# A change to a kernel

A Trainium2 kernel in Tile for eight cores. Each change is traced through the code before it is run; then its result is given, and at the end why.

## The inputs

From the reference program:

~~~python
kernel_name = 'mk_prb_d1_jaxref_r8_0a79ff'
_drawn_inputs = setup_float32
def setup_float32(seed: int=0):
    np.random.seed(seed)
    _w = jnp.asarray
    def _L0_attn_setup():
        import jax, jax.numpy as jnp
        import numpy as np
        D_MODEL = 128
        N_HEADS = 16
        D_HEAD = 64
        LAMBDA_INIT = 0.8
        key = jax.random.key(0)
        ks = jax.random.split(key, 6)
        B, S = (2, 256)
        std = 0.02
        x = jax.random.normal(ks[0], (B, S, D_MODEL), dtype=jnp.float32)
        Wq = jax.random.normal(ks[1], (D_MODEL, 2 * N_HEADS * D_HEAD), dtype=jnp.float32) * std
        Wk = jax.random.normal(ks[2], (D_MODEL, 2 * N_HEADS * D_HEAD), dtype=jnp.float32) * std
        Wv = jax.random.normal(ks[3], (D_MODEL, 2 * N_HEADS * D_HEAD), dtype=jnp.float32) * std
        Wo = jax.random.normal(ks[4], (N_HEADS * D_HEAD, D_MODEL), dtype=jnp.float32) * std
        lq1 = jnp.zeros((D_HEAD,), dtype=jnp.float32)
        lk1 = jnp.zeros((D_HEAD,), dtype=jnp.float32)
        lq2 = jnp.zeros((D_HEAD,), dtype=jnp.float32)
        lk2 = jnp.zeros((D_HEAD,), dtype=jnp.float32)
        return {'x': x, 'Wq': Wq, 'Wk': Wk, 'Wv': Wv, 'Wo': Wo, 'lq1': lq1, 'lk1': lk1, 'lq2': lq2, 'lk2': lk2}
    _L0_attn_in = _L0_attn_setup()
    def _L0_ffn_setup():
        import jax, jax.numpy as jnp
        import numpy as np
        T, Z, D_DIM = (8, 256, 128)
        N_EXP, P_SLOT, H = (64, 32, 128)
        LN_EPS = 1e-05
        key = jax.random.key(0)
        k = jax.random.split(key, 5)
        s = 0.02
        return {'x': jax.random.normal(k[0], (T, Z, D_DIM), dtype=jnp.float32), 'phi_w': jax.random.normal(k[1], (N_EXP * P_SLOT, D_DIM), dtype=jnp.float32) * s, 'phi_b': jax.random.normal(k[2], (N_EXP * P_SLOT,), dtype=jnp.float32) * s, 'expert_w': jax.random.normal(k[3], (N_EXP, D_DIM, H), dtype=jnp.float32) * s, 'expert_b': jax.random.normal(k[4], (N_EXP, H), dtype=jnp.float32) * s}
    _L0_ffn_in = _L0_ffn_setup()
    _d = {'L0_attn_x': _L0_attn_in['x'], 'L0_attn_Wq': _L0_attn_in['Wq'], 'L0_attn_Wk': _L0_attn_in['Wk'], 'L0_attn_Wv': _L0_attn_in['Wv'], 'L0_attn_Wo': _L0_attn_in['Wo'], 'L0_attn_lq1': _L0_attn_in['lq1'], 'L0_attn_lk1': _L0_attn_in['lk1'], 'L0_attn_lq2': _L0_attn_in['lq2'], 'L0_attn_lk2': _L0_attn_in['lk2'], 'L0_ffn_phi_w': _L0_ffn_in['phi_w'], 'L0_ffn_phi_b': _L0_ffn_in['phi_b'], 'L0_ffn_expert_w': _L0_ffn_in['expert_w'], 'L0_ffn_expert_b': _L0_ffn_in['expert_b']}
    _x0 = _d['L0_attn_x']
    _d['L0_attn_x'] = jax.random.normal(jax.random.fold_in(jax.random.key(0), 1), (16, 256, 128), dtype=_x0.dtype)
    del _x0
    return _d
def setup_float32(seed=0):
    import zlib
    import numpy as np
    out = dict(_drawn_inputs(seed))
    spreads = {'L0_attn_lq1': (0.0, 2.0),
     'L0_attn_lk1': (0.0, 2.0),
     'L0_attn_lq2': (0.0, 0.8),
     'L0_attn_lk2': (0.0, 0.8)}
    factors = {'L0_attn_Wq': 8.0,
     'L0_attn_Wk': 8.0,
     'L0_attn_Wv': 8.0,
     'L0_attn_Wo': 8.0,
     'L0_ffn_phi_b': 64.0,
     'L0_ffn_phi_w': 8.0,
     'L0_ffn_expert_w': 8.0,
     'L0_ffn_expert_b': 55.394}
    for name, (base, spread) in spreads.items():
        noise = np.random.default_rng([zlib.crc32(name.encode()), seed]).standard_normal(out[name].shape)
        drawn = base * np.exp(spread * noise) if base else spread * noise
        out[name] = jnp.asarray(drawn.astype(out[name].dtype))
    for name, factor in factors.items():
        out[name] = (out[name] * factor).astype(out[name].dtype)
    return out
def setup_inputs():
    return {k: jnp.asarray(v).astype(jnp.bfloat16) for k, v in setup_float32(0).items()}
~~~

## The kernel

This version passes the check below. Parts that the changes do not touch are left out, as marked.

~~~python
import concourse.bass as bass
import concourse.tile as tile
from concourse import mybir
ALL = ("core_a", "core_b", "hbm")
GROUPS = [list(range(8))]
F32 = mybir.dt.float32
# ... lines 7 to 12 stand in the diff
        "L0_ffn_expert_w": (ALL, None, None),
        "L0_ffn_expert_b": (ALL, None),
    }
def kernel(tc, ins, outs):
    nc = tc.nc
    x_in = ins["L0_attn_x"]
    out = outs[0]
    from contextlib import ExitStack
    with ExitStack() as es:
        cst = es.enter_context(tc.sbuf_pool(name="cst", bufs=1))
        big = es.enter_context(tc.sbuf_pool(name="big", bufs=1))
        pp = es.enter_context(tc.sbuf_pool(name="pp", bufs=4))
        slow = es.enter_context(tc.sbuf_pool(name="slow", bufs=1))
        ps_sc = es.enter_context(tc.psum_pool(name="ps_sc", bufs=2))
        ps_mm = es.enter_context(tc.psum_pool(name="ps_mm", bufs=3))
        ps_pv = es.enter_context(tc.psum_pool(name="ps_pv", bufs=1))
        def mm_tile(shape, dt, name):
            return ps_mm.tile(shape, dt, name=name, tag="mm")
        def pv_tile(shape, dt, name):
            return ps_pv.tile(shape, dt, name=name, tag="pv")
# ... lines 33 to 50 stand in the diff
        nc.sync.dma_start(out=wo_sb[:], in_=ins["L0_attn_Wo"][:, :].rearrange("(c k) d -> k c d", k=128))
        ew_sb = big.tile([128, 8, 128], BF16, name="ew_sb")
# ... lines 53 to 120 stand in the diff
                ca += 0.093
            eng = force or ("act" if load["act"] + ca <= load["dve"] + cd else "dve")
            if eng == "act":
                load["act"] += ca
                if scale is None:
                    nc.scalar.copy(out=dst, in_=src)
                else:
                    nc.scalar.activation(dst, src, ACTF.Copy, scale=scale)
            else:
                load["dve"] += cd
                if scale is None:
                    nc.vector.tensor_copy(out=dst, in_=src)
                else:
# ... lines 134 to 144 stand in the diff
            evac(v_sb[:, i, 8 * q:8 * q + 8, 0:64], vps[:].rearrange("t (h d) -> t h d", d=64), 512,
                 scale=OUT_SCALE if q < 2 else nlam[:])
        phiT = big.tile([128, 2048], BF16, name="phiT")
        phib = cst.tile([128, 16], F32, name="phib")
        def phi_t(g):
# ... lines 150 to 158 left out
        eT = big.tile([128, 16, 512], BF16, name="eT")
        sums = {}
        def logits(c):
            lg = mm_tile([128, 512], F32, "lg")
# ... lines 163 to 165 left out
        def add_sums():
            sums["ps"] = mm_tile([128, 512], F32, "sums_ps")
            for c in range(16):
                r = slice(64 * (c % 2), 64 * (c % 2) + 64)
                nc.tensor.matmul(sums["ps"][r, :], lhsT=selc[:, c // 2, :], rhs=eT[:, c, :], start=(c < 2), stop=(c >= 14),
                                 skip_group_check=True)
            evac(ssb[:], sums["ps"][:], 512)
        rc = cst.tile([128, 512], BF16, name="rc")
# ... lines 174 to 187 stand in the diff
                nc.tensor.matmul(rc_ps[:, 128 * i:128 * i + 128], lhsT=rrep[:, i, :, :].rearrange("z a p -> z (a p)"),
                                 rhs=ident[:], start=True, stop=True)
            evac(rc[:], rc_ps[:], 512)
        dz = big.tile([128, 4, 16, 128], BF16, name="dz")
        def dispatch(i, h):
            tp = mm_tile([128, 8, 128], BF16, "tp")
# ... lines 194 to 204 left out
        xr = big.tile([128, 8, 256], BF16, name="xr")
        def xtilde(g):
# ... lines 207 to 211 left out
        def all_to_all():
            with tc.collective(replica_groups=GROUPS, shared_outs=[xr[:]], sems=1) as cc:
                (recv,) = cc.sems
                inc = cc.remote_dma_broadcast_einops(xr[:], xp[:], remote_sem=recv, rearrange="R P S F -> S P R F")
                cc.wait_inc(recv, inc, acquire=[xr[:]])
        ct = big.tile([128, 16, 512], BF16, name="ct")
        def combine(g):
            nc.vector.tensor_tensor(out=ct[:, 2 * g:2 * g + 2, :], in0=eT[:, 2 * g:2 * g + 2, :],
# ... lines 220 to 263 stand in the diff
        pairs = [(h, br) for h in range(8) for br in range(2)]
        LEAD = 4
        steps = [(0, *pairs[j]) for j in range(LEAD)]
        for j in range(16):
            steps.append((1, *pairs[j]))
# ... lines 269 to 271 left out
        rden_all = cst.tile([128, 32, 2, 2, 1], F32, name="rden_all")
        def scores(s):
            b, h, br = steps[s]
            c = h + 8 * br
            sc = sc_tile("sc")
            t0 = 256 * b
            for j in range(2):
                r = slice(64 * j, 64 * j + 64)
                nc.tensor.matmul(sc[:, j, 0:256], lhsT=kT[r, c, t0:t0 + 128], rhs=qT[r, c, t0:t0 + 256], start=True, stop=True)
# ... lines 281 to 294 stand in the diff
                nc.tensor.matmul(pv[:, 0, j, :], lhsT=p[:, j, 0, :], rhs=v0, start=True, stop=True)
                nc.tensor.matmul(pv[:, 1, j, :], lhsT=p[:, j, 1, :], rhs=v0, start=True, stop=False)
                nc.tensor.matmul(pv[:, 1, j, :], lhsT=p[:, j, 2, :], rhs=v1, start=False, stop=True)
            return pv
        def normalise(b, c, pv, rden):
            nc.vector.reciprocal(out=rden, in_=pv[:, :, :, 64:65])
            nc.vector.tensor_tensor(out=o[b][:, :, bass.ds(2 * c, 2), :], in0=pv[:, :, :, 0:64],
                                    in1=rden.broadcast_to([128, 2, 2, 64]), op=ALU.mult)
        def add_branches(eng, b, h):
            eng.tensor_tensor(out=oc[b][:, :, h, :], in0=o[b][:, :, 2 * h:2 * h + 2, :].rearrange("s a h d -> s a (h d)"),
                              in1=o[b][:, :, 16 + 2 * h:18 + 2 * h, :].rearrange("s a h d -> s a (h d)"), op=ALU.add)
        def weighted(s):
            b, h, br = steps[s]
            c = h + 8 * br
            pv = pv_block(b, c, ptile.pop(s))
            normalise(b, c, pv, rden_all[:, s, :, :, :])
# ... lines 311 to 329 stand in the diff
            for n, k in enumerate(ks):
                nc.tensor.matmul(f_ps[:], lhsT=bad[:, k:k + 1], rhs=onec[:, 0:1], start=(n == 0), stop=(n == len(ks) - 1))
# ... lines 332 to 341 stand in the diff
            lv = lg.rearrange(view, p=32)
            g = lv.shape[1]
            r = slow.tile([128, g], F32, name="r_s", tag="r_s")
            rb = r[:].unsqueeze(2).broadcast_to(list(lv.shape))
            nc.vector.tensor_reduce(out=r[:], in_=lv, axis=mybir.AxisListType.X, op=ALU.max)
            nc.vector.tensor_tensor(out=lv, in0=lv, in1=rb, op=ALU.subtract)
            nc.scalar.activation(lg, lg, ACTF.Exp)
            nc.vector.tensor_reduce(out=r[:], in_=lv, axis=mybir.AxisListType.X, op=ALU.add)
            nc.vector.reciprocal(out=r[:], in_=r[:])
# ... lines 351 to 386 stand in the diff
                        sv = ss.rearrange("t j a s -> t j (a s)")
                        for a in range(2):
                            blk = sv[:, :, 128 * a:256 * a + 128]
                            nc.vector.tensor_reduce(out=mx[:, a, :], in_=blk, axis=mybir.AxisListType.X, op=ALU.max)
# ... lines 391 to 506 stand in the diff
~~~

## The check

Each version is built for the chip and then run in the instruction-level simulator with its race detector on. The run must end, and the outputs must be finite and agree with the reference within bounds. A version can fail by a data race, a semaphore race, a deadlock, NaN or inf, wrong values, a read of memory that it has not written, or a refusal by the build. The simulator fills memory that was never written with NaN and refuses most reads of bytes that still belong to an earlier tile. Tile gives a tile its slot at its first write; tiles of one tag take their slots in the order in which the code first writes them, while other ready work may be reordered; a deadlock over slots is found when the kernel is built. The race detector takes semaphore waits and drains, with what follows from them, as order. Queue order serves between TensorE's matmuls and transposes, except in the row-tile case below; on another engine it does not order a compute instruction's write after an earlier compute instruction's read, whatever the distance. It also counts as data races, when nothing orders them, two engines on one PSUM bank and 32-partition quadrant, reads included; two matmuls from different row tiles of one tiling mode into one bank and quadrant; and two Pool instructions in which different Q7 cores both read or both write the same 16 partitions, the cores being counted from each operand's start partition. A wait on an engine's compute instruction covers its earlier compute instructions. Most reads of SBUF or PSUM bytes last written under another tensor's name are refused, padding included.

## Change 1, to the kernel above

~~~diff
--- before.py
+++ after.py
@@ -7,6 +7,7 @@
 BF16 = mybir.dt.bfloat16
 ALU = mybir.AluOpType
 ACTF = mybir.ActivationFunctionType
+E = mybir.EngineType
 def input_shard_spec():
     return {
         "L0_attn_x": (ALL, None, None),
@@ -33,18 +34,25 @@
         def sc_tile(name):
             return ps_sc.tile([128, 2, 512], F32, name=name, tag="sc")
         x_sb = cst.tile([128, 4, 128], BF16, name="x_sb")
-        nc.sync.dma_start(out=x_sb[:], in_=x_in[:, :, :].rearrange("b (i p) d -> p (b i) d", p=128))
-        w_sb = {}
-        for nm in ("Wq", "Wk", "Wv"):
-            w_sb[nm] = big.tile([128, 2048], BF16, name=nm + "_sb")
-            nc.sync.dma_start(out=w_sb[nm][:], in_=ins["L0_attn_" + nm][:, :])
-        phi_sb = big.tile([128, 16, 128], BF16, name="phi_sb")
-        phi_src = ins["L0_ffn_phi_w"][:, :].rearrange("(c k) d -> k c d", k=128)
+        for b in range(2):
+            nc.sync.dma_start(out=x_sb[:, 2 * b:2 * b + 2, :], in_=x_in[b, :, :].rearrange("(i p) d -> p i d", p=128))
+        w_sb = {nm: big.tile([128, 2048], BF16, name=nm + "_sb") for nm in ("Wq", "Wk", "Wv")}
+        def load_w(nm, half):
+            r = slice(1024 * half, 1024 * half + 1024)
+            nc.sync.dma_start(out=w_sb[nm][:, r], in_=ins["L0_attn_" + nm][:, r])
+        load_w("Wq", 0)
+        load_w("Wk", 0)
         lq = cst.tile([128, 4, 64], BF16, name="lq")
         for j, nm in enumerate(("lq1", "lq2", "lk1", "lk2")):
             nc.scalar.dma_start(out=lq[:, j, :], in_=ins["L0_attn_" + nm][:].partition_broadcast(128))
         phib_sb = cst.tile([16, 128], BF16, name="phib_sb")
         nc.scalar.dma_start(out=phib_sb[:], in_=ins["L0_ffn_phi_b"][:].rearrange("(c k) -> c k", k=128))
+        load_w("Wq", 1)
+        load_w("Wk", 1)
+        load_w("Wv", 0)
+        load_w("Wv", 1)
+        phi_sb = big.tile([128, 16, 128], BF16, name="phi_sb")
+        phi_src = ins["L0_ffn_phi_w"][:, :].rearrange("(c k) d -> k c d", k=128)
         nc.sync.dma_start(out=phi_sb[:, 0:8, :], in_=phi_src[:, 0:8, :])
         nc.sync.dma_start(out=phi_sb[:, 8:16, :], in_=phi_src[:, 8:16, :])
         wo_sb = big.tile([128, 8, 128], BF16, name="wo_sb")
@@ -53,68 +61,79 @@
         nc.sync.dma_start(out=ew_sb[:], in_=ins["L0_ffn_expert_w"][:, :, :].rearrange("n d h -> d n h"))
         eb_sb = cst.tile([128, 2, 128], BF16, name="eb_sb")
         xq_sb = cst.tile([128, 4, 128], BF16, name="xq_sb")
-        nc.sync.dma_start(out=xq_sb[:], in_=x_in[:, :, :].flatten_outer_dims().rearrange("(p a) d -> p a d", a=4))
+        nc.sync.dma_start(out=xq_sb[:].rearrange("p (b a) d -> p b (a d)", b=2), in_=x_in[:, :, :].rearrange("b (p a) d -> p b (a d)", a=2))
         phir_sb = cst.tile([1, 2048], BF16, name="phir_sb")
         nc.sync.dma_start(out=phir_sb[:], in_=ins["L0_ffn_phi_b"][:].unsqueeze(0))
         for n in range(8):
             nc.sync.dma_start(out=eb_sb[32 * (n % 4):32 * (n % 4) + 32, n // 4, :],
                               in_=ins["L0_ffn_expert_b"][n, :].partition_broadcast(32))
+        order = es.enter_context(tc.manual_schedule(engines={E.PE, E.DVE, E.Activation, E.Pool}))
         ident = cst.tile([128, 128], BF16, name="ident")
         mhalf = cst.tile([128, 4], F32, name="mhalf")
+        v_sb = big.tile([128, 4, 32, 65], BF16, name="v_sb")
+        perm = cst.tile([128, 32, 4], BF16, name="perm")
+        selc = cst.tile([128, 8, 64], BF16, name="selc")
+        zsel = cst.tile([128, 96], BF16, name="zsel")
+        onec = cst.tile([128, 128], BF16, name="onec")
+        lexp = cst.tile([128, 2], F32, name="lexp")
+        nc.vector.memset(ident[:], 0.0)
+        nc.vector.memset(perm[:], 0.0)
+        nc.vector.memset(onec[:], 1.0)
+        nc.vector.memset(selc[:], 1.0)
+        nc.scalar.activation(lexp[:], onec[:, 0:2], ACTF.Exp)
         nc.gpsimd.memset(mhalf[:], -0.5)
-        nc.vector.memset(ident[:], 0.0)
         nc.gpsimd.affine_select(out=ident[:], in_=ident[:], pattern=[[-1, 128]], compare_op=ALU.not_equal,
                                 fill=1.0, base=0, channel_multiplier=1)
-        v_sb = big.tile([128, 4, 32, 65], BF16, name="v_sb")
-        perm = cst.tile([128, 32, 4], BF16, name="perm")
-        nc.vector.memset(perm[:], 0.0)
-        selc = cst.tile([128, 8, 64], BF16, name="selc")
-        nc.vector.memset(selc[:], 1.0)
-        zsel = cst.tile([128, 96], BF16, name="zsel")
+        nc.gpsimd.memset(v_sb[:, :, :, 64:65], 1.0)
         xn = cst.tile([128, 4, 128], BF16, name="xn")
         st = cst.tile([128, 4, 6], F32, name="st")
         mv = cst.tile([128, 4, 2], F32, name="mv")
         rstd = cst.tile([128, 4], F32, name="rstd")
-        for i in range(4):
-            nc.vector.bn_stats(out=st[:, i, :], in_=x_sb[:, i, :])
-            nc.vector.bn_aggr(out=mv[:, i, :], in_=st[:, i, :])
-        nc.vector.tensor_scalar(out=rstd[:], in0=mv[:, :, 1], scalar1=1e-5, scalar2=None, op0=ALU.add)
-        nc.gpsimd.tensor_tensor(out=rstd[:], in0=rstd[:], in1=mhalf[:], op=ALU.pow)
         xnT = cst.tile([128, 512], BF16, name="xnT")
-        xt_ps = mm_tile([128, 512], BF16, "xt_ps")
-        for i in range(4):
-            nc.vector.tensor_scalar(out=xn[:, i, :], in0=x_sb[:, i, :], scalar1=mv[:, i, 0:1],
-                                    scalar2=rstd[:, i:i + 1], op0=ALU.subtract, op1=ALU.mult)
-            nc.tensor.transpose(xt_ps[:, 128 * i:128 * i + 128], xn[:, i, :], ident[:])
-        nc.vector.tensor_copy(out=xnT[:], in_=xt_ps[:])
+        def stats(b):
+            for i in (2 * b, 2 * b + 1):
+                nc.vector.bn_stats(out=st[:, i, :], in_=x_sb[:, i, :])
+                nc.vector.bn_aggr(out=mv[:, i, :], in_=st[:, i, :])
+            r = rstd[:, 2 * b:2 * b + 2]
+            nc.vector.tensor_scalar(out=r, in0=mv[:, 2 * b:2 * b + 2, 1], scalar1=1e-5, scalar2=None, op0=ALU.add)
+            nc.gpsimd.tensor_tensor(out=r, in0=r, in1=mhalf[:, 0:2], op=ALU.pow)
+        def normed(b):
+            xt_ps = mm_tile([128, 256], BF16, "xt_ps")
+            for k in range(2):
+                i = 2 * b + k
+                nc.vector.tensor_scalar(out=xn[:, i, :], in0=x_sb[:, i, :], scalar1=mv[:, i, 0:1],
+                                        scalar2=rstd[:, i:i + 1], op0=ALU.subtract, op1=ALU.mult)
+                nc.tensor.transpose(xt_ps[:, 128 * k:128 * k + 128], xn[:, i, :], ident[:])
+            nc.vector.tensor_copy(out=xnT[:, 256 * b:256 * b + 256], in_=xt_ps[:])
+        stats(0)
+        stats(1)
         nc.gpsimd.affine_select(out=perm[:], in_=perm[:], pattern=[[-1, 32], [-32, 4]], compare_op=ALU.not_equal,
                                 fill=1.0, base=0, channel_multiplier=1)
-        nc.gpsimd.affine_select(out=selc[:, :, 32:64], in_=selc[:, :, 32:64], pattern=[[128, 8], [-32, 32]],
-                                compare_op=ALU.is_ge, fill=0.0, base=0, channel_multiplier=1)
-        nc.gpsimd.affine_select(out=selc[:, :, 32:64], in_=selc[:, :, 32:64], pattern=[[-128, 8], [32, 32]],
-                                compare_op=ALU.is_ge, fill=0.0, base=31, channel_multiplier=-1)
-        nc.gpsimd.tensor_copy(out=zsel[:, 0:32], in_=ident[:, 32:64])
-        nc.gpsimd.tensor_copy(out=zsel[:, 32:64], in_=ident[:, 96:128])
-        nc.gpsimd.tensor_tensor(out=zsel[:, 64:96], in0=ident[:, 0:32], in1=ident[:, 64:96], op=ALU.add)
-        nc.gpsimd.memset(v_sb[:, :, :, 64:65], 1.0)
-        onec = cst.tile([128, 128], BF16, name="onec")
-        nc.gpsimd.memset(onec[:], 1.0)
+        def late_constants():
+            nc.gpsimd.affine_select(out=selc[:, :, 32:64], in_=selc[:, :, 32:64], pattern=[[128, 8], [-32, 32]],
+                                    compare_op=ALU.is_ge, fill=0.0, base=0, channel_multiplier=1)
+            nc.gpsimd.affine_select(out=selc[:, :, 32:64], in_=selc[:, :, 32:64], pattern=[[-128, 8], [32, 32]],
+                                    compare_op=ALU.is_ge, fill=0.0, base=31, channel_multiplier=-1)
+            nc.gpsimd.tensor_copy(out=zsel[:, 0:32], in_=ident[:, 32:64])
+            nc.gpsimd.tensor_copy(out=zsel[:, 32:64], in_=ident[:, 96:128])
+            nc.gpsimd.tensor_tensor(out=zsel[:, 64:96], in0=ident[:, 0:32], in1=ident[:, 64:96], op=ALU.add)
         LAMBDA_INIT = 0.8
         OUT_SCALE = 1.0 - LAMBDA_INIT
         lprod = cst.tile([128, 2, 64], F32, name="lprod")
-        nc.vector.tensor_tensor(out=lprod[:], in0=lq[:, 0:2, :], in1=lq[:, 2:4, :], op=ALU.mult)
         ldot = cst.tile([128, 2], F32, name="ldot")
-        nc.vector.tensor_reduce(out=ldot[:], in_=lprod[:], axis=mybir.AxisListType.X, op=ALU.add)
-        lexp = cst.tile([128, 2], F32, name="lexp")
-        nc.scalar.activation(lexp[:], ldot[:], ACTF.Exp)
         ndiff = cst.tile([128, 1], F32, name="ndiff")
-        nc.vector.tensor_tensor(out=ndiff[:], in0=lexp[:, 1:2], in1=lexp[:, 0:1], op=ALU.subtract)
         nlam = cst.tile([128, 1], F32, name="nlam")
-        nc.vector.tensor_scalar(out=nlam[:], in0=ndiff[:], scalar1=-LAMBDA_INIT, scalar2=OUT_SCALE, op0=ALU.add, op1=ALU.mult)
         sel32 = cst.tile([128, 32], F32, name="sel32")
-        nc.vector.tensor_reduce(out=sel32[:], in_=ident[:].rearrange("k (j m) -> k m j", j=4), axis=mybir.AxisListType.X, op=ALU.add)
-        nc.vector.tensor_copy(out=selc[:, :, 0:32], in_=sel32[:].unsqueeze(1).broadcast_to([128, 8, 32]))
-        load = {"act": 1.3, "dve": 3.0}
+        def lambdas():
+            nc.vector.tensor_tensor(out=lprod[:], in0=lq[:, 0:2, :], in1=lq[:, 2:4, :], op=ALU.mult)
+            nc.vector.tensor_reduce(out=ldot[:], in_=lprod[:], axis=mybir.AxisListType.X, op=ALU.add)
+            nc.scalar.activation(lexp[:], ldot[:], ACTF.Exp)
+            nc.vector.tensor_tensor(out=ndiff[:], in0=lexp[:, 1:2], in1=lexp[:, 0:1], op=ALU.subtract)
+            nc.vector.tensor_scalar(out=nlam[:], in0=ndiff[:], scalar1=-LAMBDA_INIT, scalar2=OUT_SCALE, op0=ALU.add, op1=ALU.mult)
+        def selectors():
+            nc.vector.tensor_reduce(out=sel32[:], in_=ident[:].rearrange("k (j m) -> k m j", j=4), axis=mybir.AxisListType.X, op=ALU.add)
+            nc.vector.tensor_copy(out=selc[:, :, 0:32], in_=sel32[:].unsqueeze(1).broadcast_to([128, 8, 32]))
+        load = {"act": 0.0, "dve": 0.0}
         def evac(dst, src, n, scale=None, force=None):
             ca, cd = (n / 1.2 + 55) / 1e3, (n / 0.96 + 68) / 1e3
             if scale is not None and not isinstance(scale, float):
@@ -134,11 +153,12 @@
                     nc.vector.tensor_scalar(out=dst, in0=src, scalar1=scale, scalar2=None, op0=ALU.mult)
         qT = big.tile([128, 16, 512], BF16, name="qT")
         kT = big.tile([128, 16, 512], BF16, name="kT")
-        def project(c):
+        def project(c, t=slice(0, 512)):
+            n = t.stop - t.start
             for w, dst in (("Wq", qT), ("Wk", kT)):
-                ps = mm_tile([128, 512], F32, "qk")
-                nc.tensor.matmul(ps[:], lhsT=w_sb[w][:, 128 * c:128 * c + 128], rhs=xnT[:], start=True, stop=True)
-                evac(dst[:, c, :], ps[:], 512)
+                ps = mm_tile([128, n], F32, "qk")
+                nc.tensor.matmul(ps[:], lhsT=w_sb[w][:, 128 * c:128 * c + 128], rhs=xnT[:, t], start=True, stop=True)
+                evac(dst[:, c, t], ps[:], n)
         def values(i, q):
             vps = mm_tile([128, 512], F32, "vps")
             nc.tensor.matmul(vps[:], lhsT=xnT[:, 128 * i:128 * i + 128], rhs=w_sb["Wv"][:, 512 * q:512 * q + 512], start=True, stop=True)
@@ -174,14 +194,18 @@
         rall = cst.tile([128, 4, 96], BF16, name="rall")
         rrep = cst.tile([128, 4, 4, 32], BF16, name="rrep")
         ssb = cst.tile([128, 512], BF16, name="ssb")
-        def norms():
-            zs = mm_tile([128, 4, 96], F32, "zs")
-            for i in range(4):
-                nc.tensor.matmul(zs[:, i, :], lhsT=ssb[:, 128 * i:128 * i + 128], rhs=zsel[:], start=True, stop=True)
+        nrm = {}
+        def norms(i):
+            if i == 0:
+                nrm["zs"] = mm_tile([128, 4, 96], F32, "zs")
+                for k in range(4):
+                    nc.tensor.matmul(nrm["zs"][:, k, :], lhsT=ssb[:, 128 * k:128 * k + 128], rhs=zsel[:], start=True, stop=True)
             with nc.allow_low_precision(reason="softmax normaliser in bf16"):
-                nc.vector.reciprocal(out=rall[:], in_=zs[:])
-            nc.vector.tensor_copy(out=rrep[:], in_=rall[:, :, 64:96].unsqueeze(2).broadcast_to([128, 4, 4, 32]))
-            load["dve"] += 2.9
+                nc.vector.reciprocal(out=rall[:, i, :], in_=nrm["zs"][:, i, :])
+            load["dve"] += 0.65
+            if i == 3:
+                nc.vector.tensor_copy(out=rrep[:], in_=rall[:, :, 64:96].unsqueeze(2).broadcast_to([128, 4, 4, 32]))
+                load["dve"] += 0.25
         def norms2():
             rc_ps = mm_tile([128, 512], F32, "rc_ps")
             for i in range(4):
@@ -220,44 +244,50 @@
                                     in1=rc[:].unsqueeze(1).broadcast_to([128, 2, 512]), op=ALU.mult)
             load["dve"] += 0.6
         ya = big.tile([128, 8, 256], BF16, name="ya")
-        def experts():
-            xs_ps = mm_tile([128, 2, 128], F32, "xs_ps")
-            for r in range(8):
-                nc.tensor.matmul(xs_ps[:].rearrange("k c d -> k (c d)"), lhsT=ident[:], rhs=xr[:, r, :], start=(r == 0), stop=(r == 7))
-            xc = cst.tile([128, 2, 128], F32, name="xc")
-            nc.vector.tensor_scalar(out=xc[:], in0=xs_ps[:], scalar1=-33000.0, scalar2=65000.0, op0=ALU.max, op1=ALU.min)
-            st2 = cst.tile([128, 2, 6], F32, name="st2")
-            mv2 = cst.tile([128, 2, 2], F32, name="mv2")
-            for k in range(2):
-                nc.vector.bn_stats(out=st2[:, k, :], in_=xc[:, k, :])
-                nc.vector.bn_aggr(out=mv2[:, k, :], in_=st2[:, k, :])
-            rstd2 = cst.tile([128, 2], F32, name="rstd2")
-            nc.vector.tensor_scalar(out=rstd2[:], in0=mv2[:, :, 1], scalar1=1e-5, scalar2=None, op0=ALU.add)
-            nc.gpsimd.tensor_tensor(out=rstd2[:], in0=rstd2[:], in1=mhalf[:, 0:2], op=ALU.pow)
-            xh = cst.tile([128, 2, 128], F32, name="xh")
-            for k in range(2):
-                nc.vector.tensor_scalar(out=xh[:, k, :], in0=xc[:, k, :], scalar1=mv2[:, k, 0:1], scalar2=rstd2[:, k:k + 1],
-                                        op0=ALU.subtract, op1=ALU.mult)
-            xt = cst.tile([128, 2, 128], BF16, name="xt")
-            nc.scalar.activation(xt[:], xh[:], ACTF.Tanh)
-            xtT_ps = mm_tile([128, 2, 128], BF16, "xtT_ps")
-            for k in range(2):
-                nc.tensor.transpose(xtT_ps[:, k, :], xt[:, k, :], ident[:])
-            xtT = cst.tile([128, 2, 32, 4], BF16, name="xtT")
-            nc.vector.tensor_copy(out=xtT[:].rearrange("d k p n -> d k (p n)"), in_=xtT_ps[:])
-            y_ps = mm_tile([128, 2, 128], F32, "y_ps")
-            for k in range(2):
-                for n in range(4):
-                    nc.tensor.matmul(y_ps[32 * n:32 * n + 32, k, :], lhsT=xtT[:, k, :, n], rhs=ew_sb[:, 4 * k + n, :], start=True, stop=True)
-            yo = cst.tile([128, 256], BF16, name="yo")
-            nc.vector.tensor_tensor(out=yo[:], in0=y_ps[:].rearrange("k a d -> k (a d)"), in1=eb_sb[:].rearrange("k a d -> k (a d)"), op=ALU.add)
-            with tc.collective(replica_groups=GROUPS, shared_outs=[ya[:]], sems=1) as cc:
-                (recv,) = cc.sems
-                inc = cc.remote_dma_broadcast_einops(ya[:], yo[:], remote_sem=recv, repeat="R p f -> S p R f")
-                cc.wait_inc(recv, inc, acquire=[ya[:]])
-            load["dve"] += 2.0
-            load["act"] += 0.3
-        gath = big.tile([128, 8, 512], BF16, name="gath")
+        xc = cst.tile([128, 2, 128], F32, name="xc")
+        st2 = cst.tile([128, 2, 6], F32, name="st2")
+        mv2 = cst.tile([128, 2, 2], F32, name="mv2")
+        rstd2 = cst.tile([128, 2], F32, name="rstd2")
+        xt = cst.tile([128, 2, 128], BF16, name="xt")
+        xtT = cst.tile([128, 2, 32, 4], BF16, name="xtT")
+        yo = cst.tile([128, 256], BF16, name="yo")
+        def experts(stage):
+            if stage == 0:
+                xs_ps = mm_tile([128, 2, 128], F32, "xs_ps")
+                for r in range(8):
+                    nc.tensor.matmul(xs_ps[:].rearrange("k c d -> k (c d)"), lhsT=ident[:], rhs=xr[:, r, :], start=(r == 0), stop=(r == 7))
+                nc.vector.tensor_scalar(out=xc[:], in0=xs_ps[:], scalar1=-33000.0, scalar2=65000.0, op0=ALU.max, op1=ALU.min)
+                for k in range(2):
+                    nc.vector.bn_stats(out=st2[:, k, :], in_=xc[:, k, :])
+                    nc.vector.bn_aggr(out=mv2[:, k, :], in_=st2[:, k, :])
+                nc.vector.tensor_scalar(out=rstd2[:], in0=mv2[:, :, 1], scalar1=1e-5, scalar2=None, op0=ALU.add)
+                nc.gpsimd.tensor_tensor(out=rstd2[:], in0=rstd2[:], in1=mhalf[:, 0:2], op=ALU.pow)
+                load["dve"] += 1.0
+            elif stage == 1:
+                for k in range(2):
+                    nc.vector.tensor_scalar(out=xc[:, k, :], in0=xc[:, k, :], scalar1=mv2[:, k, 0:1], scalar2=rstd2[:, k:k + 1],
+                                            op0=ALU.subtract, op1=ALU.mult)
+                nc.scalar.activation(xt[:], xc[:], ACTF.Tanh)
+                load["dve"] += 0.5
+                load["act"] += 0.3
+            elif stage == 2:
+                xtT_ps = mm_tile([128, 2, 128], BF16, "xtT_ps")
+                for k in range(2):
+                    nc.tensor.transpose(xtT_ps[:, k, :], xt[:, k, :], ident[:])
+                nc.vector.tensor_copy(out=xtT[:].rearrange("d k p n -> d k (p n)"), in_=xtT_ps[:])
+                load["dve"] += 0.2
+            else:
+                y_ps = mm_tile([128, 2, 128], F32, "y_ps")
+                for k in range(2):
+                    for n in range(4):
+                        nc.tensor.matmul(y_ps[32 * n:32 * n + 32, k, :], lhsT=xtT[:, k, :, n], rhs=ew_sb[:, 4 * k + n, :], start=True, stop=True)
+                nc.vector.tensor_tensor(out=yo[:], in0=y_ps[:].rearrange("k a d -> k (a d)"), in1=eb_sb[:].rearrange("k a d -> k (a d)"), op=ALU.add)
+                with tc.collective(replica_groups=GROUPS, shared_outs=[ya[:]], sems=1) as cc:
+                    (recv,) = cc.sems
+                    inc = cc.remote_dma_broadcast_einops(ya[:], yo[:], remote_sem=recv, repeat="R p f -> S p R f")
+                    cc.wait_inc(recv, inc, acquire=[ya[:]])
+                load["dve"] += 0.35
+        gath = [big.tile([128, 8, 256], BF16, name=f"gath{b}") for b in range(2)]
         o = [big.tile([128, 2, 32, 64], BF16, name=f"o{b}") for b in range(2)]
         oc = [big.tile([128, 2, 8, 128], BF16, name=f"oc{b}") for b in range(2)]
         oT = big.tile([128, 8, 512], BF16, name="oT")
@@ -281,14 +311,18 @@
             for j in range(2):
                 r = slice(64 * j, 64 * j + 64)
                 nc.tensor.matmul(sc[:, j, 256:384], lhsT=kT[r, c, t0 + 128:t0 + 256], rhs=qT[r, c, t0 + 128:t0 + 256], start=True, stop=True)
+            sctile[s] = sc
+        sctile = {}
+        def exps(s):
+            sc = sctile.pop(s)
             p = pp.tile([128, 2, 3, 128], BF16, name="p", tag="p")
             nc.scalar.activation(p[:].rearrange("t j a s -> t j (a s)"), sc[:, :, 0:384], ACTF.Exp, scale=0.125)
             load["act"] += 0.69
             nc.gpsimd.affine_select(out=p[:, :, 0:3:2, :], in_=p[:, :, 0:3:2, :], pattern=[[0, 2], [0, 2], [1, 128]],
                                     compare_op=ALU.is_ge, fill=0.0, base=0, channel_multiplier=-1)
             ptile[s] = p
-        def pv_block(b, c, p):
-            pv = ps_pv.tile([128, 2, 2, 65], F32, name="pv", tag="pv")
+        def pv_block(b, c, p, pv=None):
+            pv = pv if pv is not None else ps_pv.tile([128, 2, 2, 65], F32, name="pv", tag="pv")[:]
             for j in range(2):
                 v0 = v_sb[:, 2 * b, bass.ds(2 * c + j, 1), :].rearrange("t e d -> t (e d)")
                 v1 = v_sb[:, 2 * b + 1, bass.ds(2 * c + j, 1), :].rearrange("t e d -> t (e d)")
@@ -311,19 +345,19 @@
             load["dve"] += 0.43
             if br == 1:
                 add_branches(nc.vector if s == 31 else nc.gpsimd, b, h)
-        def out_t(b, h):
-            otp = mm_tile([128, 256], BF16, "otp")
+        def out_t(b, h, otp=None):
+            otp = otp if otp is not None else mm_tile([128, 256], BF16, "otp")[:]
             for a in range(2):
                 nc.tensor.transpose(otp[:, 128 * a:128 * a + 128], oc[b][:, a, h, :], ident[:])
-            nc.vector.tensor_copy(out=oT[:, h, 256 * b:256 * b + 256], in_=otp[:])
+            nc.vector.tensor_copy(out=oT[:, h, 256 * b:256 * b + 256], in_=otp)
             load["dve"] += 0.2
-        bad = cst.tile([128, 3], BF16, name="bad")
+        bad = cst.tile([128, 5], BF16, name="bad")
         LO, HI = 1e-18, 1e18
-        def count_bad(k, x, n):
-            lim = cst.tile([128, n], F32, name=f"lim{k}")
+        def count_bad(k, x, n, dt=F32):
+            lim = cst.tile([128, n], dt, name=f"lim{k}")
             nc.vector.tensor_scalar(out=lim[:], in0=x, scalar1=LO, scalar2=HI, op0=ALU.max, op1=ALU.min)
-            nc.vector.tensor_tensor(out=lim[:], in0=lim[:], in1=x, op=ALU.not_equal)
             with nc.allow_low_precision(reason="a count that is only compared with zero"):
+                nc.vector.tensor_tensor(out=lim[:], in0=lim[:], in1=x, op=ALU.not_equal)
                 nc.vector.tensor_reduce(out=bad[:, k:k + 1], in_=lim[:], axis=mybir.AxisListType.X, op=ALU.add)
         def flag(ks, name):
             f_ps = mm_tile([1, 1], F32, name + "_ps")
@@ -332,10 +366,10 @@
             f_sb = cst.tile([1, 1], mybir.dt.int32, name=name)
             nc.vector.tensor_copy(out=f_sb[:], in_=f_ps[:])
             return f_sb
-        def group_softmax(i, view, dst, buf):
-            lg = buf[:].rearrange("k c t -> k (c t)")[:, 0:4096].bitcast(F32)
+        def group_softmax(i, view, dst, buf, two):
+            lg = buf[:, 0:4096].bitcast(F32)
             for q in range(4):
-                ps = mm_tile([128, 512], F32, "lgs")
+                ps = two[q % 2]
                 nc.tensor.matmul(ps[:], lhsT=xnT[:, 128 * i:128 * i + 128], rhs=phiT[:, 512 * q:512 * q + 512], start=True, stop=False)
                 nc.tensor.matmul(ps[:], lhsT=onec[0:1, :], rhs=phir_sb[:, 512 * q:512 * q + 512], start=False, stop=True)
                 nc.vector.tensor_copy(out=lg[:, 512 * q:512 * q + 512], in_=ps[:])
@@ -351,36 +385,39 @@
             nc.vector.tensor_tensor(out=lv, in0=lv, in1=rb, op=ALU.mult)
             nc.vector.tensor_copy(out=dst, in_=lg.rearrange("z (c n p) -> z c n p", n=4, p=32))
         def safe_dispatch(f_sb):
-            engs = [mybir.EngineType.PE, mybir.EngineType.DVE, mybir.EngineType.Activation]
+            engs = [E.PE, E.DVE, E.Activation]
             rv = nc.values_load(f_sb[0:1, 0:1], engines=engs, min_val=0, max_val=1 << 24)
-            with tc.If(rv > 0):
+            with tc.If(rv > 0, preferred_fallthrough_block=False):
+                two = [mm_tile([128, 512], F32, f"two{k}") for k in range(2)]
                 for i in range(4):
-                    group_softmax(i, "z (n p) -> z n p", dz[:, i, :, :].rearrange("z c (p n) -> z c n p", n=4), ct)
-        def safe_tail(f_sb):
+                    group_softmax(i, "z (n p) -> z n p", dz[:, i, :, :].rearrange("z c (p n) -> z c n p", n=4), ct[:].rearrange("k c t -> k (c t)"), two)
+        dzt = dz[:, 1:4, :, :].rearrange("z i c m -> z (i c m)")
+        def safe_tail(bt, f_sb):
             rv = nc.values_load(f_sb[0:1, 0:1], min_val=0, max_val=1 << 24)
-            with tc.If(rv > 0):
-                for i in range(4):
-                    group_softmax(i, "z (n p) -> z p n", dz[:, 0, :, :].rearrange("z c (n p) -> z c n p", n=4), eT)
+            with tc.If(rv > 0, preferred_fallthrough_block=False):
+                two = [mm_tile([128, 512], F32, f"two{k}") for k in range(2)]
+                for i in (2 * bt, 2 * bt + 1):
+                    group_softmax(i, "z (n p) -> z p n", dz[:, 0, :, :].rearrange("z c (n p) -> z c n p", n=4), dzt, two)
                     for g in range(2):
-                        tp = mm_tile([128, 1024], BF16, "tps")
+                        tp = two[g][:].bitcast(BF16)
                         for c in range(8):
                             nc.tensor.transpose(tp[:, 128 * c:128 * c + 128], dz[:, 0, 8 * g + c, :], ident[:])
-                        nc.vector.tensor_copy(out=ct[:, 8 * g:8 * g + 8, 128 * i:128 * i + 128], in_=tp[:].rearrange("k (c t) -> k c t", c=8))
+                        nc.vector.tensor_copy(out=ct[:, 8 * g:8 * g + 8, 128 * i:128 * i + 128], in_=tp.rearrange("k (c t) -> k c t", c=8))
                 with tc.For_i(0, 16, 1) as c:
-                    qs, ks = eT[:, 0, :], eT[:, 1, :]
+                    qs, ks = dz[:, 0, 0:4, :].rearrange("z c m -> z (c m)"), dz[:, 0, 4:8, :].rearrange("z c m -> z (c m)")
                     nc.vector.tensor_copy(out=qs, in_=qT[:, bass.ds(c, 1), :].rearrange("k c t -> k (c t)"))
                     nc.vector.tensor_copy(out=ks, in_=kT[:, bass.ds(c, 1), :].rearrange("k c t -> k (c t)"))
-                    for b in range(2):
+                    for b in (bt,):
                         t0 = 256 * b
-                        sc = sc_tile("sc")
+                        ss = dz[:, 1, 0:12, :].rearrange("z c m -> z (c m)").bitcast(F32).rearrange("k (j a s) -> k j a s", j=2, a=3)
                         for j in range(2):
                             r = slice(64 * j, 64 * j + 64)
                             for a in range(2):
                                 n = 128 * a + 128
-                                nc.tensor.matmul(sc[:, j, 128 * a:128 * a + n], lhsT=qs[r, t0 + 128 * a:t0 + 128 * a + 128],
+                                nc.tensor.matmul(two[j][:, 128 * a:128 * a + n], lhsT=qs[r, t0 + 128 * a:t0 + 128 * a + 128],
                                                  rhs=ks[r, t0:t0 + n], start=True, stop=True)
-                        ss = eT[:, 2:5, :].rearrange("k c t -> k (c t)").bitcast(F32).rearrange("k (j a s) -> k j a s", j=2, a=3)
-                        nc.scalar.activation(ss.rearrange("t j a s -> t j (a s)"), sc[:, :, 0:384], ACTF.Copy, scale=0.125)
+                        for j in range(2):
+                            nc.scalar.activation(ss[:, j, :, :].rearrange("t a s -> t (a s)"), two[j][:, 0:384], ACTF.Copy, scale=0.125)
                         nc.gpsimd.affine_select(out=ss[:, :, 0:3:2, :], in_=ss[:, :, 0:3:2, :], pattern=[[0, 2], [0, 2], [-1, 128]],
                                                 compare_op=ALU.is_ge, fill=-1e30, base=0, channel_multiplier=1)
                         mx = slow.tile([128, 2, 2], F32, name="mx", tag="mx")
@@ -391,116 +428,147 @@
                             nc.vector.tensor_tensor(out=blk, in0=blk, in1=mx[:, a, :].unsqueeze(2).broadcast_to(list(blk.shape)), op=ALU.subtract)
                         pb = pp.tile([128, 2, 3, 128], BF16, name="pb", tag="p")
                         nc.scalar.activation(pb[:], ss, ACTF.Exp)
-                        pt_ps = mm_tile([128, 6, 128], BF16, "pts")
+                        pt_ps = two[0][:].bitcast(BF16)[:, 0:768].rearrange("t (k s) -> t k s", k=6)
                         for k in range(6):
                             nc.tensor.transpose(pt_ps[:, k, :], pb[:, k // 3, k % 3, :], ident[:])
                         p = pp.tile([128, 2, 3, 128], BF16, name="ps_", tag="p")
-                        nc.vector.tensor_copy(out=p[:].rearrange("t j a s -> t (j a) s"), in_=pt_ps[:])
+                        nc.vector.tensor_copy(out=p[:].rearrange("t j a s -> t (j a) s"), in_=pt_ps)
                         rd_s = slow.tile([128, 2, 2, 1], F32, name="rd_s", tag="rd_s")
-                        normalise(b, c, pv_block(b, c, p), rd_s[:])
-                for b in range(2):
-                    for h in range(8):
-                        add_branches(nc.vector, b, h)
-                        out_t(b, h)
-                final()
+                        pv = two[1][:, 0:260].rearrange("s (a j d) -> s a j d", a=2, j=2)
+                        normalise(b, c, pv_block(b, c, p, pv), rd_s[:])
+                for h in range(8):
+                    add_branches(nc.vector, bt, h)
+                    out_t(bt, h, two[h % 2][:].bitcast(BF16)[:, 0:256])
+                fin[bt] = two[0][:, 0:256].rearrange("p (a d) -> p a d", a=2)
+                final(bt)
         fin = {}
-        def fin_start():
-            fin["ps"] = mm_tile([128, 4, 128], F32, "fin")
-            nc.tensor.matmul(fin["ps"][:].rearrange("t a d -> t (a d)"), lhsT=ident[:], rhs=xq_sb[:].rearrange("t a d -> t (a d)"),
-                             start=True, stop=False, skip_group_check=True)
-        def ffn_out(a):
+        def ffn_out(b, a):
+            if a == 0 and b not in fin:
+                fin[b] = mm_tile([128, 2, 128], F32, "fin")[:]
+            t0 = 256 * b
             for c in range(16):
-                nc.tensor.matmul(fin["ps"][:, a, :], lhsT=ct[:, c, a:512:4], rhs=ya[:, c // 2, 128 * (c % 2):128 * (c % 2) + 128],
-                                 start=False, stop=False, skip_group_check=True)
-        def proj(h):
-            for a in range(4):
-                nc.tensor.matmul(fin["ps"][:, a, :], lhsT=oT[:, h, a:512:4], rhs=wo_sb[:, h, :], start=False,
+                nc.tensor.matmul(fin[b][:, a, :], lhsT=ct[:, c, t0 + a:t0 + 256:2], rhs=ya[:, c // 2, 128 * (c % 2):128 * (c % 2) + 128],
+                                 start=(a == 0 and c == 0), stop=False, skip_group_check=True)
+        def proj(b, h):
+            t0 = 256 * b
+            for a in range(2):
+                nc.tensor.matmul(fin[b][:, a, :], lhsT=oT[:, h, t0 + a:t0 + 256:2], rhs=wo_sb[:, h, :], start=False,
                                  stop=(h == 7), skip_group_check=True)
-        res = cst.tile([128, 512], BF16, name="res")
-        def result():
-            src = fin["ps"][:].rearrange("t a d -> t (a d)")
-            nc.scalar.copy(out=res[:, 0:256], in_=src[:, 0:256])
-            nc.vector.tensor_copy(out=res[:, 256:512], in_=src[:, 256:512])
-        def final():
-            fin_start()
-            for a in range(4):
-                ffn_out(a)
+        res = [cst.tile([128, 2, 128], BF16, name=f"res{b}") for b in range(2)]
+        def result(b):
+            nc.vector.tensor_tensor(out=res[b][:], in0=fin[b], in1=xq_sb[:, 2 * b:2 * b + 2, :], op=ALU.add)
+        def final(b):
+            for a in range(2):
+                ffn_out(b, a)
             for h in range(8):
-                proj(h)
-            result()
-        def send():
-            with tc.collective(replica_groups=GROUPS, shared_outs=[gath[:]], sems=1) as cc:
+                proj(b, h)
+            result(b)
+        def send(b):
+            with tc.collective(replica_groups=GROUPS, shared_outs=[gath[b][:]], sems=1) as cc:
                 (recv,) = cc.sems
-                inc = cc.remote_dma_broadcast_einops(gath[:], res[:], remote_sem=recv, repeat="R p f -> S p R f")
-                cc.wait_inc(recv, inc, acquire=[gath[:]])
-            ov = out[:, :, :].flatten_outer_dims().rearrange("(r p a) d -> p r (a d)", r=8, a=4)
-            nc.sync.dma_start(out=ov[:, 0:4, :], in_=gath[:, 0:4, :])
-            nc.scalar.dma_start(out=ov[:, 4:8, :], in_=gath[:, 4:8, :])
-        fill = {s: [] for s in range(33)}
+                inc = cc.remote_dma_broadcast_einops(gath[b][:], res[b][:].rearrange("p a d -> p (a d)"), remote_sem=recv, repeat="R p f -> S p R f")
+                cc.wait_inc(recv, inc, acquire=[gath[b][:]])
+            ov = out[:, :, :].flatten_outer_dims().rearrange("(r b p a) d -> b p r (a d)", r=8, b=2, a=2)
+            nc.sync.dma_start(out=ov[b], in_=gath[b][:])
+        fill = {s: [] for s in range(36)}
         def at(s, f, *a):
             fill[s].append((f, a))
         def need(b, j):
             return steps.index((b, *pairs[j]))
         chunk = [h + 8 * br for h, br in pairs]
-        for j in range(2, 16):
-            at(max(need(0, j) - 2, 0), project, chunk[j])
-        for i in (2, 3):
-            at(1, values, i, 0)
-            at(2, values, i, 2)
+        den = rden_all[:].rearrange("s t a j o -> s t (a j o)")
+        B0, B1 = slice(0, 256), slice(256, 512)
+        last0 = steps.index((0, 7, 1))
+        S0 = [s for s in range(32) if steps[s][0] == 0]
+        S1 = [s for s in range(32) if steps[s][0] == 1]
+        flags = {}
+        for j in range(16):
+            if j < 4:
+                at(need(1, j) - 4, project, chunk[j], B1)
+            else:
+                at(need(0, j) // 2 * 2 - 4, project, chunk[j])
+        at(0, values, 2, 0)
+        at(0, values, 3, 0)
+        at(1, values, 2, 2)
+        at(1, values, 3, 2)
         for i in range(4):
             lim = need(i // 2, 8)
-            at(lim - 4 + (i % 2), values, i, 1)
-            at(lim - 2 + (i % 2), values, i, 3)
+            at(lim - 5 + (i % 2), values, i, 1)
+            at(lim - 3 + (i % 2), values, i, 3)
         at(0, phi_t, 0)
-        at(0, phi_t, 1)
+        at(1, phi_t, 1)
+        at(0, selectors)
+        at(0, late_constants)
         for c in range(16):
-            at(1 + c // 2, logits, c)
-        at(9, add_sums)
-        at(10, norms)
-        at(11, norms2)
+            at(2 + c // 2, logits, c)
+        at(10, add_sums)
+        for i in range(4):
+            at(11 + i // 2, norms, i)
+        at(14, norms2)
+        at(12, count_bad, 0, rall[:].rearrange("z i m -> z (i m)"), 384, BF16)
         k = 0
-        for h in range(2):
-            for i in range(4):
-                at(12 + k // 2, dispatch, i, h)
+        for i in range(4):
+            for h in range(2):
+                at((12, 13, 13, 13, 14, 14, 14, 15)[k], dispatch, i, h)
                 k += 1
+        at(14, lambda: flags.update(F=flag([0], "flagF")))
+        at(15, lambda: safe_dispatch(flags["F"]))
+        for g in range(4):
+            at(16 + g // 2, xtilde, g)
+        at(17, all_to_all)
         for g in range(8):
-            at(17 + g, combine, g)
-        at(21, experts)
-        at(25, fin_start)
-        for a in range(4):
-            at(26 + a, ffn_out, a)
+            at(16 + g // 2, combine, g)
+        for k in range(4):
+            at(21 + k, experts, k)
         for s in range(32):
             b, h, br = steps[s]
             if br == 1 and (b, h) != (1, 7):
-                at(min(s + 2, 31), out_t, b, h)
+                at(s + 2, out_t, b, h)
+        at(27, ffn_out, 0, 0)
+        at(27, ffn_out, 0, 1)
+        at(29, ffn_out, 1, 0)
+        at(30, ffn_out, 1, 1)
+        for h in range(8):
+            at(max(need(0, 2 * h + 1) + 2, 28), proj, 0, h)
+        at(last0 + 1, count_bad, 1, den[:, S0[0]:S0[-1] + 1, :].rearrange("s t a -> s (t a)"), 4 * (S0[-1] + 1 - S0[0]))
+        at(last0 + 2, result, 0)
+        at(last0 + 2, lambda: flags.update(A=flag([0, 1], "flagA")))
+        at(last0 + 3, lambda: safe_tail(0, flags["A"]))
+        at(last0 + 3, send, 0)
+        at(31, count_bad, 2, den[:, S1[0]:30, :].rearrange("s t a -> s (t a)"), 4 * (30 - S1[0]))
         for h in range(7):
-            at(min(max(30, need(1, 2 * h + 1) + 3), 31), proj, h)
-        fF = {}
-        def check_f():
-            count_bad(0, rall[:].rearrange("z i m -> z (i m)"), 384)
-            fF["f"] = flag([0], "flagF")
-        at(11, check_f)
-        at(15, lambda: safe_dispatch(fF["f"]))
-        for g in range(4):
-            at(16 + g // 2, xtilde, g)
-        at(18, all_to_all)
-        at(31, count_bad, 1, rden_all[:, 0:30, :, :, :].rearrange("s t a j o -> s (t a j o)"), 120)
-        with tc.manual_schedule(engines={mybir.EngineType.PE}):
-            project(chunk[0])
-            scores(0)
-            project(chunk[1])
-            for q in (0, 2):
-                values(0, q)
-                values(1, q)
-            for s in range(32):
-                if s + 1 < 32:
-                    scores(s + 1)
-                for f, a in fill[s]:
-                    f(*a)
-                weighted(s)
-            out_t(1, 7)
-            proj(7)
-            result()
-            count_bad(2, rden_all[:, 30:32, :, :, :].rearrange("s t a j o -> s (t a j o)"), 8)
-            safe_tail(flag([0, 1, 2], "flagA"))
-        send()
+            at(max(need(1, 2 * h + 1) + 2, 31), proj, 1, h)
+        def run(s):
+            for f, a in fill[s]:
+                f(*a)
+        normed(0)
+        project(chunk[0], B0)
+        project(chunk[1], B0)
+        scores(0)
+        exps(0)
+        scores(1)
+        exps(1)
+        normed(1)
+        lambdas()
+        project(chunk[2], B0)
+        project(chunk[3], B0)
+        for q in (0, 2):
+            values(0, q)
+            values(1, q)
+        for s in range(0, 32, 2):
+            if s + 2 < 32:
+                scores(s + 2)
+                scores(s + 3)
+                exps(s + 2)
+            run(s)
+            weighted(s)
+            if s + 2 < 32:
+                exps(s + 3)
+            run(s + 1)
+            weighted(s + 1)
+        out_t(1, 7)
+        proj(1, 7)
+        result(1)
+        count_bad(3, den[:, 30:32, :].rearrange("s t a -> s (t a)"), 8)
+        safe_tail(1, flag([0, 2, 3], "flagB"))
+        send(1)
~~~

### Trace

1. Hunks in order.
 - The alias `E` is added.
 - x, Wq, Wk and Wv load in pieces. `xq_sb` changes from token 4p+a to (b, 2p+a). `manual_schedule` now covers PE, DVE, Activation and Pool.
 - Constants move, LayerNorm splits into `stats(b)` and `normed(b)`, and helpers appear (`late_constants`, `lambdas`, `selectors`).
 - `project` takes a token slice, `norms` takes i, and `experts` takes a stage. `gath` and `res` become one per batch.
 - `scores` splits off `exps`. `pv_block` and `out_t` accept a given PSUM view. `bad` has 5 columns.
 - The fallbacks use two "mm" tiles, and `safe_tail` takes its scratch in `dz`. `fin`, `proj`, `result` and `send` go per batch, and the fill table and main loop are rewritten.

2. Loads and startup. `x_sb[:, 2b:2b+2, :]` for b=0,1 covers i=0..3. Halves 0:1024 and 1024:2048 cover each weight. `normed(0)` writes `xnT[:, 0:256]` from statistics i=0,1, and `project(chunk[0], B0)` reads only that range. `normed(1)` precedes `project(..., B1)` and `values(2, 0)`. `lexp` is first written from `onec[:, 0:2]`, which the DVE memset one line earlier has filled. `nlam` is written in `lambdas()` before `values(0, 2)` reads it. `v_sb[..., 64:65]` is set before any PV. No read comes first.

3. Pool constants. `selc` is filled by DVE, then columns 32:64 change on Pool and 0:32 on DVE in fill[0]; the reader is `add_sums` at 10. `zsel` is written in fill[0] and read by `norms(0)` at 11. All operands start at partition 0, so each Q7 core stays on its own 16 partitions. The dependencies are tile accesses and receive semaphores.

4. The step order. The append after `steps.append((1, ...))` is left out, but 32 slots in `rden_all` and LEAD=4 fit b0 at 0..3, b1 j at 4+2j and b0 j+4 at 5+2j, with b1 at 28..31 last. Then `last0` = 27. The checks below rest on that reading; `need` itself is computed from `steps`.

5. Are projections in time? `scores(s+2)` and `scores(s+3)` open iteration s. Step 4 (b1, j=0) is scored in iteration 2; `project(chunk[0], B1)` sits at 0. Step 5 (b0, j=4) is scored in iteration 2; its project is at 5//2*2-4 = 0. Middle: step 13 (b0, j=8) is scored in iteration 10, projected at 8. Last: step 27 is scored in iteration 24, projected at 22. b1 j≥4 takes the full-width project of the same chunk: j=4 is step 12, projected at 0. Steps 2 and 3 use chunks projected before the loop. In time throughout.

6. Values. Head group q=1 or 3 is first needed at 13 for b0, written at 8,9,10,11, and at 20 for b1, written at 15,16,17,18. Groups 0 and 2 of b1 are written at 0 and 1, first used at 4. Closed.

7. Can slots deadlock now that four engines are pinned to code order? "sc" has 2: scores 2,3 take the slots of 0,1, whose `exps` were already issued. In iteration s, `exps(s)` and `exps(s+1)` both precede `scores(s+2)`. "p" has 4: at `exps(s+2)` steps s, s+1, s+2 are live; `weighted(s)` frees one before `exps(s+3)`. "pv" has 1, read in the same `weighted`. Every release stands earlier in code order.

8. "mm" has 3. `zs` is held from 11 to the end of `norms(3)` at 12, leaving two. `fin[0]` is held 27..29 and `fin[1]` from 29. In fill[29] the order is `out_t(0,7)`, `ffn_out(1,0)`, `proj(0,7)`, `result(0)`, flagA, so at most two fins plus one passing tile. At 30 `safe_tail(0)` takes `two0` and `two1` beside `fin[1]`: exactly three, since `result(0)` has read `fin[0]`. Its "p" tag needs two beside p30 and p31: exactly four. `safe_tail(1)` starts after `result(1)`. Banks: 2·2+3+1 = 8.

9. Accumulation in `fin[b]`. The first matmul, a=0 c=0, has `start`; the Trainium skill's page on PSUM says this clears the bits of the whole bank over the written quadrants, so the a=1 columns overwrite first and then add. b=0: `ffn_out` at 27, `proj` from 28, h=7 at 29. b=1: `ffn_out` at 29 and 30, `proj` from 31, h=7 at the end. No second start clears a half-built sum. In the y tile, start only follows finished columns.

10. Normaliser chain. logits run at 2..9 after `phi_t` at 0 and 1; `add_sums` at 10; `norms` 0,1 at 11 and 2,3 at 12; `count_bad(0)` is appended after them. `dispatch(0,0)` is at 12, the last at 15 before `safe_dispatch`, which is before `xtilde` at 16. `norms2` at 14 reads `rrep` from 12; `combine` from 16 reads `rc`. `all_to_all` is appended after the last `xtilde` at 17. The bf16 limit tile leaves in-range bf16 values equal, so no false count. `ya` is ready at 24, used at 27.

11. Flags. `den[:, 0:28]` is counted at 28, before `weighted(28)` but after 27. `den[:, 4:30]` is counted at 31, after 29. `den[:, 30:32]` is counted after the loop. Widths are 112, 104 and 8, matching the arguments. `bad` columns 0..3 are written before use; column 4 is never read.

12. Does fallback scratch collide? `dzt` has 6144 bf16 and the buffer takes 4096, apart from destination `dz[:, 0]`. `ss` is 1536 bf16 = 768 fp32 = 2·3·128. Scores with row halves j=0,1 go to `two[0]` and `two[1]`, separate banks. PV at `two[1][:, 0:260]` fits 512. `ct` is rewritten only for columns of batch `bt`, so `ffn_out(1, ...)` is untouched. `eT` is no longer used. All views share the tile's own name.

13. Output indexing. `ct[:, c, t0+a:t0+256:2]` gives 128 tokens 2p+a, as does `oT`; `xq_sb` holds the same. `(r b p a)` is 8·2·128·2 = 4096, equal to 16·256. `ov[b]` is [128, 8, 256], matching `gath[b]`. `result` has one PSUM input and one SBUF input on DVE: legal.

14. Collectives. Four are issued in one code order on all cores, with their own sems and destinations. `send(0)` may leave Pool waiting, but every peer's part precedes its own wait. The conditional blocks hold no collective, so cores cannot disagree on the sequence. The keyword `preferred_fallthrough_block` is not settled by the printed lines. SBUF does not grow: `xh` goes, `res` and `gath` keep their totals.

15. Weighing. The riskiest new access is the fallback at step 30 taking two "mm" slots and two "p" slots while `fin[1]`, p30 and p31 are live. It closes through `at(last0 + 2, result, 0)` and the exact counts three and four. No fault follows from the printed lines; remaining doubt lies in the wider manual schedule around conditionals and collectives. Forecast: it passes.

Verdict before the run: it passes the check (chance of passing: 79 in 100).

### Result

The version passed the check.

## Why change 1 passed

A near version read memory that it had not written, or went out of bounds:

~~~text
concourse.bass_interp.WorkerFailure: Worker process crashed during simulation: 1 (exit code 1), 2 (exit code 1), 3 (exit code 1), 4 (exit code 1), 5 (exit code 1), 6 (exit code 1), 7 (exit code 1), 8 (exit code 1)
Worker 1 raised RuntimeError: Attempt to read data for sbuf tensor kT_199 (id: 37) accessed memory that's uninitialized
(The other workers' errors are in this exception's `raised`, and on stderr.)
~~~

From that version to this one (the hunks that bear on the fault; 4 others are left out):

~~~diff
--- before.py
+++ after.py
@@ -482,6 +483,9 @@
         S1 = [s for s in range(32) if steps[s][0] == 1]
         flags = {}
-        for j in range(2, 16):
-            at(max(need(0, j) - 4, 0), project, chunk[j])
+        for j in range(16):
+            if j < 4:
+                at(need(1, j) - 4, project, chunk[j], B1)
+            else:
+                at(need(0, j) // 2 * 2 - 4, project, chunk[j])
         at(0, values, 2, 0)
         at(0, values, 3, 0)
@@ -540,16 +544,16 @@
         normed(0)
         project(chunk[0], B0)
+        project(chunk[1], B0)
         scores(0)
         exps(0)
+        scores(1)
+        exps(1)
         normed(1)
         lambdas()
-        project(chunk[1], B0)
-        scores(1)
-        exps(1)
+        project(chunk[2], B0)
+        project(chunk[3], B0)
         for q in (0, 2):
             values(0, q)
             values(1, q)
-        project(chunk[0], B1)
-        project(chunk[1], B1)
         for s in range(0, 32, 2):
             if s + 2 < 32:
~~~

The place most easily broken is the start of the pair loop. Iteration 0 issues `scores(s + 2)` and `scores(s + 3)`, which are steps 2 and 3, before `run(s)`, so nothing in `fill[0]` can feed them. Those steps read `kT[r, c, t0:t0 + 128]` with `chunk[2]` = 1 and `chunk[3]` = 9. In this version `project(chunk[2], B0)` and `project(chunk[3], B0)` stand before the loop, so both slices are written.

In the near version the only writers of those two chunks came from `at(max(need(0, j) - 4, 0), project, chunk[j])`. With `need` equal to 2 and 3, both landed in `fill[0]`, behind the scores in the pinned TensorE order. The message names `kT` and no slice. The read is most likely the first matmul of `scores(2)`, since `chunk[0]` and `chunk[1]` were projected before their scores.

The deciding rule is how Tile orders this code: of a tile's writers, a read in straight code waits only for those traced before it. The message supplies the refusal of unwritten bytes.

Later pairs hold too. Step 5 is scored in iteration 2 and projected at 0, step 13 in iteration 10 and projected at 8, step 27 in iteration 24 and projected at 22.

On a chip. No chip run of this version is shown, and a pass in the simulator leaves that open.

The trace in hindsight. The forecast was right. Step 5 decided it: "Steps 2 and 3 use chunks projected before the loop" is exactly what the near version lacked, though step 15 ranked the fallback's slots as the larger risk.

One false step. Step 2 says that the memset of `onec` stands one line before the first write of `lexp`; it stands two lines before, with the memset of `selc` between them, and the order it relies on holds all the same.

Steps 4 to 6, 8, 9 and 11 use a step order whose append is left out; the counts 112 and 104 are computed from that order and do not confirm it. The pass settles that the build takes `preferred_fallthrough_block` and finds no slot cycle. Whether either fallback arm ran is not shown.

To carry over. When a software-pipelined loop under a manual schedule issues its reads for later steps ahead of its fill work, list for each step the iteration that issues the read, and check that its producer was traced earlier, above all for the first steps, where a clamp such as `max(..., 0)` can hide a missing lead.
